# A change to a kernel

A Trainium2 kernel in raw Bass. Each change is traced through the code before it is run; then its result is given, and at the end why.

## The inputs

The reference program's inputs, by name, type and shape:

~~~text
L0_attn_x: float32 [4, 1024, 128]
L0_attn_w_qkv: float32 [384, 128]
L0_attn_b_qkv: float32 [384]
L0_attn_w_lepe: float32 [128, 1, 3]
L0_attn_b_lepe: float32 [128]
L0_ffn_g_shared: float32 [128]
L0_ffn_W1_s: float32 [2, 128, 512]
L0_ffn_b1_s: float32 [2, 512]
L0_ffn_W2_s: float32 [2, 512, 128]
L0_ffn_b2_s: float32 [2, 128]
L0_ffn_g_routed: float32 [128]
L0_ffn_W1_r: float32 [8, 128, 512]
L0_ffn_b1_r: float32 [8, 512]
L0_ffn_W2_r: float32 [8, 512, 128]
L0_ffn_b2_r: float32 [8, 128]
L0_ffn_centroids: float32 [128, 8]
~~~

## The kernel

This version passes the check below. Parts that the changes do not touch are left out, as marked.

~~~python
import concourse.bass as bass
from concourse import mybir
from contextlib import ExitStack
P = 128
C = 128
B, T = 4, 1024
NTOK = B * T
TILES = NTOK // P
BT = T // P
H, D = 16, 8
HG, J = 4, 4
GF = J * D
HID = 512
HT = HID // P
ES, ER = 2, 8
E = ES + ER
TOPK = 2
ROUTED = TOPK * NTOK // 512 + ER - 1
CH = 512
NCH = NTOK // CH
CT = CH // P
B1_AT, B2_AT = HID, HID + HT
W2_ROW = HID + HT + C
SCALE = float(D) ** -0.5
LN_EPS = 1e-5
RMS_EPS = 1.1920929e-07
F32 = mybir.dt.float32
F32R = mybir.dt.float32r
ALU = mybir.AluOpType
ACT = mybir.ActivationFunctionType
AX = mybir.AxisListType
def wait_apart(eng, sem, value, passed):
    eng.wait_ge(sem, value)
    eng.sem_inc(passed, 1)
class Chain:
    def __init__(self, eng, sem, base=0, passed=None):
        self.eng, self.sem, self.base, self.n, self.passed = eng, sem, base, 0, passed
    def did(self, ins):
        ins.then_inc(self.sem, 1)
        self.n += 1
        return ins
    def settle(self, apart=False):
        self.eng.wait_ge(self.sem, self.base + self.n)
        if apart:
            self.eng.sem_inc(self.passed, 1)
def prologue(nc, keep, ffn, io, psum):
    QT = BT
    STEPS = 6
    ZERO = ROUTED * C
    with ExitStack() as ctx:
        def sb(name, shape, dt=F32):
            return ctx.enter_context(nc.sbuf_tensor(name, shape, dt))
        def sem(name):
            return ctx.enter_context(nc.semaphore(name))
# ... lines 55 to 103 left out
        def _(sp):
            x_v = io["x"].rearrange("b (t p) c -> b p t c", p=P)
            for b in range(B):
                sp.dma_start(x_q[:, b, :, :], x_v[b, :, :, :]).then_inc(x_in[b], 16)
                if b == 0:
                    sp.dma_start(ident[:, :], io["ident"]).then_inc(const_in, 16)
                    sp.dma_start(gains[:, :], io["gains"]).then_inc(const_in, 16)
                    sp.dma_start(cent[:, :], io["cent"]).then_inc(const_in, 16)
                    sp.dma_start(ffn["rank"][:, :, :], io["rank"]).then_inc(const_in, 16)
            sp.dma_start(w1_in[:, :, :], io["w1"][:, 0:ES, :]).then_inc(w1_ld, 16)
            for k in ("before", "ones", "steps", "places"):
                sp.dma_start(ffn[k][:, :], io[k]).then_inc(count_in, 16)
            sp.dma_start(ffn["w2s"][:, :, :], io["w2"][:, 0:ES, :]).then_inc(ffn_in, 16)
            for k in ("wv", "cols", "gain_r"):
                sp.dma_start(ffn[k][:, :], io[k]).then_inc(ffn_in, 16)
            sp.wait_ge(zero_ok, 1)
            rows = ZERO // C
            blank = io["slots"].rearrange("(g p r) c -> g p (r c)", p=P, r=rows)
            for g in range(ROUTED * CH // (P * rows)):
                sp.dma_start(blank[g, :, :], zero[:, :]).then_inc(zero_st, 16)
            sp.wait_ge(zero_st, 16 * (ROUTED * CH // (P * rows)))
            sp.wait_ge(ffn_in, 64)
            sp.wait_ge(count_in, 64)
        @block.gpsimd
        def _(pool):
            nc.gpsimd.memset(zero[:, :], 0.0).then_inc(zero_ok, 1)
        @block.vector
        def _(dve):
            def batch(b):
                own_steps = Chain(dve, own, b * STEPS, passed)
                xb = x_q[:, b, :, :]
                dve.wait_ge(x_in[b], 16)
                for t in range(QT):
                    last = nc.vector.bn_stats(st[:, t, :], xb[:, t, :])
                own_steps.did(last)
                if b > 0:
                    low_parts(b - 1)
                own_steps.settle(apart=True)
                for t in range(QT):
                    last = nc.vector.bn_aggr(mv[:, t, :], st[:, t, :])
                own_steps.did(last)
                own_steps.settle()
                nc.vector.tensor_scalar(var_eps[:, :], mv[:, :, 1], LN_EPS, None, ALU.add).then_inc(var_ok, 1)
                dve.wait_ge(var_ok, b + 1)
                own_steps.did(nc.vector.reciprocal(rvar[:, :], var_eps[:, :]))
                own_steps.settle()
                own_steps.did(nc.vector.tensor_tensor(ms[:, :], mv[:, :, 1], rvar[:, :], ALU.mult))
                own_steps.settle()
                nc.vector.tensor_scalar(ms_eps[:, :], ms[:, :], RMS_EPS, None, ALU.add).then_inc(ms_ok, 1)
                dve.wait_ge(sd_ok, b + 1)
                own_steps.did(nc.vector.reciprocal(rstd[:, :], sd[:, :]))
                dve.wait_ge(rms_ok, b + 1)
                if b > 0:
                    dve.wait_ge(xr_ok, QT * b)
                own_steps.did(nc.vector.reciprocal(rrms[:, :], rms[:, :]))
                own_steps.settle()
                dve.sem_inc(rrms_ok, 1)
                for t in range(QT):
                    nc.vector.tensor_scalar(acc[:, b * QT + t, :], xb[:, t, :], mv[:, t, 0:1], rstd[:, t:t + 1],
                                            ALU.subtract, ALU.mult).then_inc(xn_ok, 1)
                assert own_steps.n == STEPS
            def low_parts(b):
                for h in range(2):
                    cols = slice(b * T + h * CH, b * T + (h + 1) * CH)
                    dve.wait_ge(xr_hi, 2 * b + h + 1)
                    nc.vector.scalar_tensor_tensor(ffn["xrl"][:, cols], tr_r[h][:, :], gains[:, 0:1],
                                                   ffn["xrh"][:, cols].bitcast(F32),
                                                   ALU.mult, ALU.subtract).then_inc(xrT_out, 1)
            dve.wait_ge(const_in, 16 * 4)
            for b in range(B):
                batch(b)
            for e in range(ES):
                dve.wait_ge(w1_hi, e + 1)
                nc.vector.tensor_tensor(ffn["w1l"][:, e, :], w1_in[:, e, :], ffn["w1h"][:, e, :].bitcast(F32),
                                        ALU.subtract).then_inc(w1_lo, 1)
            low_parts(B - 1)
        @block.scalar
        def _(act):
            act.wait_ge(const_in, 16 * 4)
            for b in range(B):
                act.wait_ge(var_ok, b + 1)
                nc.scalar.activation(sd[:, :], var_eps[:, :], ACT.Sqrt).then_inc(sd_ok, 1)
                act.wait_ge(ms_ok, b + 1)
                nc.scalar.activation(rms[:, :], ms_eps[:, :], ACT.Sqrt).then_inc(rms_ok, 1)
                act.wait_ge(rrms_ok, b + 1)
                for t in range(QT):
                    act.wait_ge(xn_ok, QT * b + t + 1)
                    nc.scalar.activation(xr_all[:, b * QT + t, :], acc[:, b * QT + t, :], ACT.Copy,
                                         scale=rrms[:, t:t + 1]).then_inc(xr_ok, 1)
                for h in range(2):
                    act.wait_ge(xnT_full, 2 * b + h + 1)
                    nc.scalar.activation(xnT[:, b * T + h * CH:b * T + (h + 1) * CH], tr_n[h][:, :],
                                         ACT.Copy).then_inc(xnT_out, 1)
                for h in range(2):
                    act.wait_ge(xrT_full, 2 * b + h + 1)
                    nc.scalar.activation(ffn["xrh"][:, b * T + h * CH:b * T + (h + 1) * CH], tr_r[h][:, :],
                                         ACT.Copy, scale=gains[:, 0:1]).then_inc(xr_hi, 1)
                if b == 1:
                    act.wait_ge(w1_ld, 16)
                    for e in range(ES):
                        nc.scalar.activation(ffn["w1h"][:, e, :], w1_in[:, e, :], ACT.Copy).then_inc(w1_hi, 1)
            act.wait_ge(logit_ok, 1)
            nc.scalar.activation(ffn["th"][:, :, :], logit[:, 0:TILES * ER].rearrange("p (t e) -> p t e", e=ER),
                                 ACT.Tanh, scale=0.5).then_inc(th_ok, 1)
            act.wait_ge(th_ok, 1)
        @block.tensor
        def _(pe):
            pe.wait_ge(const_in, 16 * 4)
            for b in range(B):
                for h in range(2):
                    pe.wait_ge(xn_ok, QT * b + 4 * (h + 1))
                    if b > 0:
                        pe.wait_ge(xnT_out, 2 * (b - 1) + h + 1)
                    for k in range(4):
                        last = nc.tensor.transpose(tr_n[h][:, k * P:(k + 1) * P], acc[:, b * QT + 4 * h + k, :],
                                                   ident[:, :])
                    last.then_inc(xnT_full, 1)
                for h in range(2):
                    pe.wait_ge(xr_ok, QT * b + 4 * (h + 1))
                    if b > 0:
                        pe.wait_ge(xrT_out, 2 * (b - 1) + h + 1)
                    for k in range(4):
                        last = nc.tensor.transpose(tr_r[h][:, k * P:(k + 1) * P], xr_all[:, b * QT + 4 * h + k, :],
                                                   ident[:, :])
                    last.then_inc(xrT_full, 1)
                pe.wait_ge(xnT_out, 2 * b + 2)
                for t in range(b * BT, (b + 1) * BT):
                    last = nc.tensor.matmul(logit[:, t * ER:(t + 1) * ER], xnT[:, t * P:(t + 1) * P], cent[:, :],
                                            start=True, stop=True)
            last.then_inc(logit_ok, 1)
def experts(nc, keep, ffn, io, psum):
    SHARED = NCH
    UNITS = SHARED + ROUTED
    LAG = 2
    HB = 4
    COUNT_AT, CONV_AT, TURN_AT = 4, 0, 5
    CONV_IN = {2: 0, 3: 1, 5: 2, 7: 3}
    SPARE, DEEP = 2, 3
    with ExitStack() as ctx:
        def sb(name, shape, dt=F32):
            return ctx.enter_context(nc.sbuf_tensor(name, shape, dt))
        def sem(name):
            return ctx.enter_context(nc.semaphore(name))
# ... lines 247 to 260 left out
        hit = sb("hit", [P, TILES, ER])
        pick = [sb(f"pick{i}", [P, TILES, ER]) for i in range(TOPK)]
        both = sb("both", [P, TILES, ER])
        part = sb("part", [P, TILES, ER])
        best = sb("best", [P, TILES])
        total = sb("total", [P, TILES])
        rtotal = sb("rtotal", [P, TILES])
        of_tile = sb("of_tile", [P, ER, TILES])
        running = sb("running", [P, ER, TILES])
        upto = sb("upto", [P, ER])
        count = sb("count", [P, ER])
        over = sb("over", [P, ER, BT])
        blocks = sb("blocks", [P, ER])
        blocks_upto = sb("blocks_upto", [P, ER])
        moved = sb("moved", [P, ER])
        past = sb("past", [P, ROUTED, ER])
        which = sb("which", [P, ROUTED])
        slot = sb("slot", [P, TILES, ER])
        slot_f = [sb(f"slot_f{i}", [P, TILES]) for i in range(TOPK)]
        nil = sb("nil", [P, TILES * ER])
        hid_ps = psum[0:HB]
        y_ps = psum[4:6]
        aux = [psum[6], psum[7]]
        passed = sem("f_passed")
        route = sem("f_route")
        both_ok = sem("f_both_ok")
        rank_full = sem("f_rank_full")
        listed = sem("f_listed")
        placed = sem("f_placed")
        ready = sem("f_ready")
        moved_in = sem("f_moved_in")
        x_in = [sem(f"f_x_in{i}") for i in range(DEEP)]
        w1_in = [sem(f"f_w1_in{i}") for i in range(DEEP)]
        w2_in = [sem(f"f_w2_in{i}") for i in range(DEEP)]
        aux_full = sem("f_aux_full")
        x_hi_ok = sem("f_x_hi_ok")
        x_lo_ok = sem("f_x_lo_ok")
        w_hi_ok = sem("f_w_hi_ok")
        w_lo_ok = sem("f_w_lo_ok")
        hid_full = sem("f_hid_full")
        gelu_ok = sem("f_gelu_ok")
        down_ok = sem("f_down_ok")
        y_out = sem("f_y_out")
        y_st = [sem(f"f_y_st{i}") for i in range(SPARE)]
        v_full = sem("f_v_full")
        v_ok = sem("f_v_ok")
        conv_own = sem("f_conv_own")
        conv_ok = sem("f_conv_ok")
        turn_full = sem("f_turn_full")
        turn_ok = sem("f_turn_ok")
        ident, xnT, acc, lep = keep["ident"], keep["xnT"], keep["acc"], keep["lep"]
        wv, cols = ffn["wv"], ffn["cols"]
        block = ctx.enter_context(nc.Block())
        def of(u):
            return ES * HT if u < SHARED else HT
        def hids_before(u):
            return ES * HT * min(u, SHARED) + HT * max(0, u - SHARED)
        def steps():
            return [(u, q) for u in range(UNITS) for q in range(of(u))]
        def next_at(u, q):
            return SHARED - 1 <= u < UNITS - 1 and q == (of(u) - 1 if u < SHARED else of(u) - 3)
        def batch_at(u, q, at):
            return CONV_IN.get(u) if q == at else None
        @block.sync
        def _(sp):
            x_v = io["slots"].rearrange("(k t p) c -> k p t c", p=P, t=CT)
            y_v = io["answers"].rearrange("(k t p) c -> k p t c", p=P, t=CT)
            e_now = [None] * DEEP
            def load_first(k):
                i = k % DEEP
                e_now[i] = sp.value_load(keep["expert"][0:1, k:k + 1], min_val=0, max_val=ER - 1)
                if k >= DEEP:
                    sp.wait_ge(x_lo_ok, k - DEEP + 1)
                    sp.wait_ge(w_lo_ok, k - DEEP + 1)
                sp.dma_start(w_raw[i][:, :], io["w1"][:, bass.ds(e_now[i] + ES, 1), :].rearrange("p a n -> p (a n)"))\
                  .then_inc(w1_in[i], 16)
                if k == 0:
                    sp.wait_ge(moved_in, 16 * TOPK * TILES)
                sp.dma_start(x_tok[i][:, :, :], x_v[k, :, :, :]).then_inc(x_in[i], 16)
            def load_second(k):
                i = k % DEEP
                if k >= DEEP:
                    sp.wait_ge(down_ok, hids_before(SHARED + k - DEEP + 1))
                    sp.wait_ge(y_out, SHARED + k - DEEP + 1)
                sp.dma_start(w_2[i][:, :], io["w2"][:, bass.ds(e_now[i] + ES, 1), :].rearrange("p a n -> p (a n)"))\
                  .then_inc(w2_in[i], 16)
            def store(k):
                sp.wait_ge(y_out, SHARED + k + 1)
                sp.dma_start(y_v[k, :, :, :], y_tok[k % SPARE][:, :, :]).then_inc(y_st[k % SPARE], 16)
            sp.wait_ge(listed, 1)
            for k in range(ROUTED + DEEP):
                if k < ROUTED:
                    load_first(k)
                if 1 <= k <= ROUTED:
                    load_second(k - 1)
                if k >= DEEP:
                    store(k - DEEP)
            for i in range(SPARE):
                sp.wait_ge(y_st[i], 16 * ((ROUTED + SPARE - 1 - i) // SPARE))
        @block.gpsimd
        def _(pool):
            pool.wait_ge(placed, 1)
            for t in range(TILES):
                for k in range(TOPK):
                    nc.gpsimd.indirect_dma_start(out=io["slots"], out_offset=bass.IndirectOffsetOnAxis(
                        ap=keep["slot"][:, k, t:t + 1], axis=0), in_=ffn["xr_all"][:, t, :], in_offset=None)\
                      .then_inc(moved_in, 16)
            pool.wait_ge(moved_in, 16 * TOPK * TILES)
        @block.tensor
        def _(pe):
            pe.sem_inc(passed, 1)
            def prepare(k):
                pe.wait_ge(x_in[k % DEEP], 16 * (k // DEEP + 1))
                if k == 0:
                    pe.wait_ge(turn_ok, 2 * B)
                elif k == 1:
                    pe.wait_ge(turn_ok, 2 * B)
                if k >= 2:
                    pe.wait_ge(x_lo_ok, k - 1)
                for t in range(CT):
                    last = nc.tensor.transpose(aux[k % 2][:, t * P:(t + 1) * P], x_tok[k % DEEP][:, t, :],
                                               ident[:, :])
                last.then_inc(aux_full, 1)
            def up(u, q):
                n = hids_before(u) + q
                bank = hid_ps[n % HB]
                if n >= HB:
                    pe.wait_ge(gelu_ok, n - HB + 1)
                if u < SHARED:
                    e, m = q // HT, slice(q % HT * P, (q % HT + 1) * P)
                    toks = slice(u * CH, (u + 1) * CH)
                    wh, wl, xh, xl = (ffn["w1h"][:, e, m], ffn["w1l"][:, e, m],
# ... lines 393 to 405 left out
            def down(u, q):
# ... lines 407 to 419 left out
                for t in range(CT):
                    last = nc.tensor.matmul(bank[:, t * P:(t + 1) * P], hidden[n % HB][:, t * P:(t + 1) * P], w2,
                                            start=q == 0 and t == 0, stop=q == of(u) - 1, skip_group_check=True)
                last.then_inc(down_ok, 1)
            def count():
                pe.wait_ge(both_ok, 1)
                flat = both[:, :, :].rearrange("p t e -> p (t e)")
                for i, lhs in enumerate(("before", "ones")):
                    nc.tensor.matmul(aux[i][:, 0:TILES * ER], ffn[lhs][:, :], flat, start=True, stop=True)\
                      .then_inc(rank_full, 1)
            def v_product(b):
                if b == 0:
                    pe.wait_ge(placed, 1)
                if b > 0:
                    pe.wait_ge(turn_ok, 2 * b)
                for h in range(2):
                    nc.tensor.matmul(aux[h][:, :], wv[:, :], xnT[:, b * T + h * CH:b * T + (h + 1) * CH],
                                     start=True, stop=True).then_inc(v_full, 1)
            def turn(b):
                pe.wait_ge(conv_ok, b + 1)
                pe.wait_ge(v_ok, 2 * b + 2)
                for h in range(2):
                    for t in range(CT):
                        last = nc.tensor.transpose(aux[h][:, t * P:(t + 1) * P],
                                                   lepe[:, (h * CT + t) * P:(h * CT + t + 1) * P], ident[:, :])
                    last.then_inc(turn_full, 1)
            order = steps()
            for i in range(len(order) + LAG):
                if i < len(order):
                    u, q = order[i]
                    up(u, q)
                    if u == 0 and q == COUNT_AT:
                        count()
                    if batch_at(u, q, CONV_AT) is not None:
                        v_product(CONV_IN[u])
                    if batch_at(u, q, TURN_AT) is not None:
                        turn(CONV_IN[u])
                    if next_at(u, q):
# ... lines 458 to 461 left out
        def _(act):
            order = steps()
            def split(k):
                i = k % SPARE
                act.wait_ge(w1_in[k % DEEP], 16 * (k // DEEP + 1))
                if k >= SPARE:
                    act.wait_ge(hid_full, hids_before(SHARED + k - SPARE + 1))
                nc.scalar.activation(w_hi[i][:, :], w_raw[k % DEEP][:, :], ACT.Copy).then_inc(w_hi_ok, 1)
                act.wait_ge(aux_full, k + 1)
                nc.scalar.activation(x_hi[i][:, :], aux[k % 2][:, :], ACT.Copy,
                                     scale=ffn["gain_r"][:, 0:1]).then_inc(x_hi_ok, 1)
            for n, (u, q) in enumerate(order):
                if u < SHARED:
                    bias = ffn["w2s"][:, q // HT, B1_AT + q % HT:B1_AT + q % HT + 1]
                else:
                    k = u - SHARED
                    bias = w_2[k % DEEP][:, B1_AT + q:B1_AT + q + 1]
                    if q == 0:
                        act.wait_ge(w2_in[k % DEEP], 16 * (k // DEEP + 1))
                act.wait_ge(hid_full, n + 1)
                if n >= HB:
                    act.wait_ge(down_ok, n - HB + 1)
                nc.scalar.activation(hidden[n % HB][:, :], hid_ps[n % HB][:, :], ACT.Gelu, bias=bias)\
                  .then_inc(gelu_ok, 1)
                if batch_at(u, q, CONV_AT + 1) is not None:
                    b = CONV_IN[u]
                    for h in range(2):
                        act.wait_ge(v_full, 2 * b + h + 1)
                        if b > 0:
                            act.wait_ge(conv_ok, b)
                        nc.scalar.activation(v_pad[:, 1 + h * CH:1 + (h + 1) * CH], aux[h][:, :],
                                             ACT.Identity, bias=cols[:, 4:5]).then_inc(v_ok, 1)
                if next_at(u, q):
                    split(u + 1 - SHARED)
        @block.vector
        def _(dve):
            nc.vector.memset(nil[:, :], 0.0).then_inc(ready, 1)
            dve.wait_ge(ready, 1)
            def over_experts(m):
                return m.rearrange("p (t a) -> p t a", a=1).broadcast_to([P, TILES, ER])
            r = Chain(dve, route)
            def step(ins):
                r.did(ins)
                r.settle()
                return ins
            step(nc.vector.tensor_scalar(score[:, :, :], ffn["th"][:, :, :], 0.5, 0.5, ALU.mult, ALU.add))
            for k in range(TOPK):
                src = score if k == 0 else left
                step(nc.vector.reduce_max(best[:, :], src[:, :, :], axis=AX.X))
                step(nc.vector.tensor_tensor(hit[:, :, :], src[:, :, :], over_experts(best[:, :]), ALU.is_ge))
                step(nc.vector.tensor_tensor(hit[:, :, :], hit[:, :, :], ffn["rank"][:, :, :], ALU.mult))
                step(nc.vector.reduce_max(best[:, :], hit[:, :, :], axis=AX.X))
                step(nc.vector.tensor_tensor(pick[k][:, :, :], hit[:, :, :], over_experts(best[:, :]), ALU.is_equal))
                if k == 0:
# ... lines 516 to 556 left out
                step(nc.vector.tensor_copy(keep["slot"][:, k, :], slot_f[k][:, :]))
# ... lines 558 to 568 left out
            def over_tiles(m):
                return m.rearrange("p (a c) -> p a c", a=1).broadcast_to([P, CT, C])
# ... lines 571 to 585 left out
            def split(k):
                i = k % SPARE
                dve.wait_ge(w_hi_ok, k + 1)
                nc.vector.tensor_tensor(w_lo[i][:, :], w_raw[k % DEEP][:, :], w_hi[i][:, :].bitcast(F32),
                                        ALU.subtract).then_inc(w_lo_ok, 1)
                dve.wait_ge(x_hi_ok, k + 1)
                nc.vector.scalar_tensor_tensor(x_lo[i][:, :], aux[k % 2][:, :], ffn["gain_r"][:, 0:1],
                                               x_hi[i][:, :].bitcast(F32),
                                               ALU.mult, ALU.subtract).then_inc(x_lo_ok, 1)
# ... lines 595 to 607 left out
            def take_turned(b):
                for h in range(2):
                    dve.wait_ge(turn_full, 2 * b + h + 1)
                    nc.vector.tensor_copy(lep[:, b * BT + h * CT:b * BT + (h + 1) * CT, :],
                                          aux[h][:, :].rearrange("p (t c) -> p t c", c=C)).then_inc(turn_ok, 1)
# ... lines 613 to 623 left out
def attention(nc, keep, io, psum):
    N = B * HG
    KT = T // P
    QH = T // CH
    SLOTS = QH * KT * J
    GROUPS = QH * KT
    HALVES = 2 * KT * J
    SB, MB = 3, 3
    W = 3 * GF
    ROWS = 32
    HI0, SECOND, THIRD, SHIFT = 0, D, 2 * D, 3 * D
    ROUNDS = 10
    LEAD = 45
    FRONT_STEPS, POOL_OUT = 12, 1
    POOL_STEPS = FRONT_STEPS + QH * POOL_OUT
    AT_SHIFT1, AT_QKV, AT_K, AT_Q, AT_SHIFT0, AT_LAST_OUT = 23, (13, 17), (3, 5), (9, 11), 54, 7
    GATHER_AT, ADD_AT, TANH_AT = 0, 8, 28
    with ExitStack() as ctx:
        def sb(name, shape, dt=F32):
            return ctx.enter_context(nc.sbuf_tensor(name, shape, dt))
        def sem(name):
            return ctx.enter_context(nc.semaphore(name))
# ... lines 646 to 670 left out
        picked = [sb(f"picked{i}", [P, KT, C]) for i in range(TOPK)]
# ... lines 672 to 709 left out
        picked_in = sem("a_picked_in")
# ... lines 711 to 718 left out
        def items(eng, body):
            for n in range(-2, N + 1):
                body(n, n % 2)
        def batch_of(n):
            return n // HG if 0 <= n < N and n % HG == 0 else None
        def has(n):
            if type(n) is not int:
                return True, True, True
            return 0 <= n < N, 0 <= n + 1 < N, n + 2 < N
        def after(n):
            return type(n) is not int or 1 <= n <= N
        def front(eng, api, f, par, own):
            eng.wait_ge(exp_f_ok, f + 1)
            wait_apart(eng, pre_ok, 2 * (f + 1), passed)
            qk = pre[:, :, 0:2 * GF]
            flat = feat[:, :, :, :].rearrange("p t j d -> p t (j d)")
            own.did(api.tensor_scalar(flat, qk, 0.0, None, ALU.max))
            own.did(api.tensor_scalar(expd[:, :, :], expd[:, :, :], 1.0, None, ALU.min))
            api.tensor_copy(v_raw[par][:, :, :, :].rearrange("p t j d -> p t (j d)"),
                            pre[:, :, 2 * GF:W]).then_inc(front_ok, 1)
# ... lines 739 to 751 left out
            own.settle(apart=True)
            if not (type(f) is int and f < 2):
                wait_apart(eng, raw_ok, 4 * (f - 1), passed)
            st = stage[par]
# ... lines 756 to 766 left out
        def turn(par, k):
            return k + 1 + (par == 0 and k < 2)
        def lone(n, s):
            return s - (SLOTS - LEAD) if type(n) is int and n == N - 1 and s >= SLOTS - LEAD else None
        def score_bank(n, par, s):
            if lone(n, s) is not None and lone(n, s) % (SB + MB) < MB:
                return m_ps[lone(n, s) % (SB + MB)]
            return s_ps[(s + par) % SB]
        def ahead(n, par, s):
            a, m, f = has(n)
            if s < SLOTS - LEAD:
                return (n, par, s + LEAD) if a else None
            return (n + 1, 1 - par, s + LEAD - SLOTS) if m else None
        def rounds_before(n):
            if type(n) is int and n < 1:
                return sum(len(schedule(i)) for i in range(-2, n))
            if type(n) is not int or n <= N - 2:
                return rounds_before(0) + ROUNDS * n - 1
            return rounds_before(n - 1) + len(schedule(n - 1))
        def round_bank(n, r):
            return psum[r] if r < len(psum) else shared_ps
        def schedule(n):
# ... lines 789 to 802 left out
            return [(*r, i) for i, r in enumerate(sorted(out, key=lambda r: r[0]))]
        def at(n, slot):
            return [(kind, part, rounds_before(n) + i) for s, kind, part, i in schedule(n) if s == slot]
        @block.sync
        def _(sp):
            for dst, src in ((w_all, "wqkv"), (bias, "bqkv"), (cosine, "cosine"), (sine, "sine")):
                sp.dma_start(dst[:, :, :], io[src]).then_inc(w_in if dst is w_all else const_in, 16)
            x_v = io["x"].rearrange("b (t p) c -> b p t c", p=P)
            out_v = io["out"].rearrange("b (h t p) (g f) -> p b g h t f", p=P, t=CT, f=GF)
            def body(n, par):
                a, m, f = has(n)
                b = batch_of(n + 1)
                if b is not None:
                    if b > 0:
                        sp.wait_ge(silu_ok, b)
                    sp.dma_start(x_b[:, :, :], x_v[b, :, :, :]).then_inc(x_b_in, 16)
                if m:
                    wait_apart(sp, raw_ok, 4 * (n + 1) + 4, passed)
                    if after(n):
                        sp.wait_ge(s_full, SLOTS * n)
                        sp.wait_ge(max_full, HALVES * n)
                    if n < 1:
                        sp.wait_ge(mask_ok, 2 * (n + 2))
                    for j in range(J):
                        rows = slice(j * ROWS, j * ROWS + SHIFT)
                        sp.dma_start(q_mask[1 - par][rows, j, :].bitcast(F32),
                                     q_raw[1 - par][rows, :].bitcast(F32)).then_inc(qmask_in[1 - par], 16)
                    for j in range(J):
                        sp.dma_start(k_mask[1 - par][j * ROWS:(j + 1) * ROWS, j, :].bitcast(F32),
                                     k_raw[1 - par][j * ROWS:(j + 1) * ROWS, :].bitcast(F32)).then_inc(kmask_in[1 - par], 16)
                if after(n):
                    store(n - 1, 1)
                if a:
                    place_shift(n, par, 1)
                    store(n, 0)
                if m:
                    place_shift(n + 1, 1 - par, 0)
            def place_shift(m, par, h):
                wait_apart(sp, shift_t_ok, 2 * m + h + 1, passed)
                sp.wait_ge(qmask_in[par], 16 * J * (m // 2 + 1))
                for j in range(J):
                    rows = slice(j * ROWS + SHIFT, j * ROWS + SHIFT + 2)
                    src = shift_t[h][j * 2 * CT:(j + 1) * 2 * CT, :].bitcast(F32)
                    sp.dma_start(q_raw[par][rows, h * CH:(h + 1) * CH].bitcast(F32),
                                 src).then_inc(shift_in[h], 16)
            def store(n, h):
                wait_apart(sp, res_ok, 2 * n + h + 1 + 2, passed)
                dst = out_v[:, bass.ds(n // HG, 1), bass.ds(n % HG, 1), h, :, :]
                sp.dma_start(dst.rearrange("p b g t f -> p (b g t) f"), result[h][:, :, :]).then_inc(res_st[h], 16)
            items(sp, body)
            for h in range(2):
                sp.wait_ge(res_st[h], 16 * (N + 1))
        @block.gpsimd
        def _(pool):
            pool.sem_inc(res_ok, 2)
            for i in range(2):
                pool.sem_inc(res_st[i], 16)
            for i in range(2):
                nc.gpsimd.memset(v_st[i][:, :, :, D:D + 1], 1.0).then_inc(v_pad_ok, 1)
                nc.gpsimd.memset(v_st[i][:, :, :, D + 1:ROWS], 0.0).then_inc(v_pad_ok, 1)
            for mask in (q_mask[0], k_mask[0]):
                nc.gpsimd.memset(mask[:, :, :].bitcast(F32), 0.0).then_inc(mask_ok, 1)
            pool.wait_ge(const_in, 48)
            def values(m, par):
                if not (type(m) is int and m < 2):
                    pool.wait_ge(pv_ok, GROUPS * (m - 1) + 2)
                wait_apart(pool, front_ok, 3 * m + 1, passed)
                nc.gpsimd.tensor_copy(v_st[par][:, :, :, 0:D].rearrange("p t j d -> p (t j) d"),
                                      v_raw[par][:, :, :, :].rearrange("p t j d -> p (t j) d")).then_inc(v_st_ok, 1)
            def gather(b):
                if b > 0:
                    pool.wait_ge(added, KT * TOPK * b)
                for k in range(TOPK):
                    for t in range(KT):
                        nc.gpsimd.indirect_dma_start(out=picked[k][:, t, :], out_offset=None, in_=io["answers"],
                                                     in_offset=bass.IndirectOffsetOnAxis(
                                                         ap=keep["slot"][:, k, b * KT + t:b * KT + t + 1], axis=0))\
                          .then_inc(picked_in, 16)
            def silu(b):
                ts = slice(b * KT, (b + 1) * KT)
                own = Chain(pool, silu_own, 3 * b)
                pool.wait_ge(tanh_ok, b + 1)
                own.did(nc.gpsimd.tensor_scalar(tanh_b[:, :, :], tanh_b[:, :, :], 0.5, 0.5, ALU.mult, ALU.add))
                own.settle()
                own.did(nc.gpsimd.tensor_tensor(acc[:, ts, :], acc[:, ts, :], tanh_b[:, :, :], ALU.mult))
                own.settle()
                own.did(nc.gpsimd.tensor_tensor(lep[:, ts, :], lep[:, ts, :], acc[:, ts, :], ALU.mult))
                own.settle()
                pool.wait_ge(x_b_in, 16 * (b + 1))
                nc.gpsimd.tensor_tensor(lep[:, ts, :], lep[:, ts, :], x_b[:, :, :], ALU.add).then_inc(silu_ok, 1)
                pool.wait_ge(silu_ok, b + 1)
            def combine(n, par, h, base):
                own = Chain(pool, pool_own, base, passed)
                pool.wait_ge(attn_ok, 2 * n + h + 1)
                if not (type(n) is int and n == 0):
                    pool.wait_ge(res_st[h], 16 * (n + 1))
                a_v = attn[h][:, :, :, :].rearrange("p t j d -> p t (j d)")
                ts = slice((n // HG) * KT + h * CT, (n // HG) * KT + (h + 1) * CT)
                fs = slice((n % HG) * GF, (n % HG + 1) * GF)
                gate = acc[:, ts, fs]
                own.did(nc.gpsimd.tensor_tensor(result[h][:, :, :], a_v, gate, ALU.mult))
                own.settle()
                nc.gpsimd.tensor_tensor(result[h][:, :, :], result[h][:, :, :],
                                        lep[:, ts, fs], ALU.add).then_inc(res_ok, 1)
            def own_front(n):
                return has(n)[2] and not (type(n) is int and n == -2)
            def steps_of(n):
                a, m, f = has(n)
                return POOL_OUT * (after(n) + a) + FRONT_STEPS * own_front(n)
            def steps_before(n):
                if type(n) is int and n < 1:
                    return sum(steps_of(i) for i in range(-2, n))
                if type(n) is not int or n <= N - 2:
                    return steps_before(0) + POOL_STEPS * n - POOL_OUT
                return steps_before(n - 1) + steps_of(n - 1)
            def body(n, par):
                a, m, f = has(n)
                base = steps_before(n)
                if type(n) is int and n == -1:
                    for mask in (q_mask[1], k_mask[1]):
                        nc.gpsimd.memset(mask[:, :, :].bitcast(F32), 0.0).then_inc(mask_ok, 1)
                if after(n):
                    combine(n - 1, 1 - par, 1, base)
                    base = base + POOL_OUT
                if own_front(n):
                    front(pool, nc.gpsimd, n + 2, par, Chain(pool, pool_own, base, passed))
                    base = base + FRONT_STEPS
                if m:
                    values(n + 1, 1 - par)
                if batch_of(n) is not None:
                    silu(batch_of(n))
                if batch_of(n + 1) is not None:
                    gather(batch_of(n + 1))
                if a:
                    combine(n, par, 0, base)
                    base = base + POOL_OUT
            items(pool, body)
        @block.tensor
        def _(pe):
            pe.wait_ge(stage_ok, 5)
            pe.wait_ge(v_pad_ok, 4)
            pe.sem_inc(pv_ok, 2)
            def score(n, par, s):
                qh, kt, j = s // (KT * J), s // J % KT, s % J
                if s == 0:
                    pe.wait_ge(kmask_in[par], 16 * J * (n // 2 + 1))
                if s in (0, SLOTS // 2):
                    pe.wait_ge(shift_in[qh], 16 * J * (n + 1))
                if lone(n, s) is None:
                    pe.wait_ge(exp_ok, SLOTS * n + turn(par, s))
                elif lone(n, s) < MB:
                    pe.wait_ge(max_ok, HALVES * (n + 3) + MB)
                else:
                    pe.wait_ge(exp_ok, SLOTS * n + s + 1 - MB)
                nc.tensor.matmul(score_bank(n, par, s)[:, :], k_mask[par][:, j, kt * P:(kt + 1) * P],
                                 q_raw[par][:, qh * CH:(qh + 1) * CH], start=True, stop=True).then_inc(s_full, 1)
            def weigh(n, par, g):
                kt = g % KT
                if g == 0:
                    pe.wait_ge(v_st_ok, n + 1)
                if kt == 0:
                    pe.wait_ge(pv_out, QH * n + g // KT + 1)
                pe.wait_ge(exp_ok, SLOTS * n + J * (g + 1) + SB)
                for j in range(J):
                    last = nc.tensor.matmul(pv_ps[j * ROWS:(j + 1) * ROWS, :], v_st[par][:, kt, j, :],
                                            prob[g % 2][:, j, :], start=kt == 0, stop=kt == KT - 1)
                last.then_inc(pv_ok, 1)
            def maxima(m, par, k):
                qt, j, kh = k // 2 // J, k // 2 % J, k % 2
                if k == 0:
                    pe.wait_ge(qmask_in[par], 16 * J * (m // 2 + 1))
                    pe.wait_ge(raw_ok, 4 * (m + 1))
                pe.wait_ge(max_ok, HALVES * (m + 2) + turn(par, k))
                nc.tensor.matmul(m_ps[(k + par) % MB][:, :], q_mask[par][:, j, qt * P:(qt + 1) * P],
                                 k_raw[par][:, kh * CH:(kh + 1) * CH], start=True, stop=True).then_inc(max_full, 1)
            def rounds(n, par, slot):
                for kind, part, r in at(n, slot):
                    bank = round_bank(n, r)
                    if kind == "qkv" and n == -2:
# ... lines 982 to 995 left out
                    for t in range(CT):
                        tile = part * CT + t
                        if kind == "qkv":
                            last = nc.tensor.matmul(bank[:, t * W:(t + 1) * W], xnT[:, (f // HG * KT + tile) * P:(f // HG * KT + tile + 1) * P],
                                                    w_all[:, f % HG, :], start=True, stop=True)
                            continue
                        dst = bank[:, t * P:(t + 1) * P]
                        if kind == "out":
                            last = nc.tensor.transpose(dst, pv_sb[:, t * P:(t + 1) * P], ident[:, :])
                            continue
                        st = stage[1 - par]
                        heads = slice(J, 2 * J) if kind == "k" else slice(0, J)
                        last = nc.tensor.matmul(dst, st[:, tile, heads, :].rearrange("p j r -> p (j r)"),
                                                ident_r[:, :], start=True, stop=True)
                    last.then_inc(round_full, 1)
            def body(n, par):
                a, m, f = has(n)
                for s in range(SLOTS):
                    if a:
                        score(n, par, s)
                    if ahead(n, par, s):
                        maxima(*ahead(n, par, s))
                    if a and s % J == 2 and s > J:
                        weigh(n, par, s // J - 1)
                    if s == 2 and after(n):
                        weigh(n - 1, 1 - par, GROUPS - 1)
                    rounds(n, par, s)
            items(pe, body)
        @block.scalar
        def _(act):
            act.sem_inc(exp_ok, SB)
            def soften(n, par, s):
                qh, kt, j = s // (KT * J), s // J % KT, s % J
                if j == 0:
                    act.wait_ge(pv_ok, GROUPS * n + s // J + 1)
                act.wait_ge(s_full, SLOTS * n + s + 1)
                nc.scalar.activation(prob[s // J % 2][:, j, :], score_bank(n, par, s)[:, :], ACT.Exp, scale=SCALE)\
                  .then_inc(exp_ok, 1)
            def rounds(n, par, slot):
                for kind, part, r in at(n, slot):
                    bank = round_bank(n, r)
                    if kind == "qkv" and part == 1:
                        act.wait_ge(pre_ok, 2 * (n + 3))
                        if not (type(n) is int and n < -1):
                            act.wait_ge(front_ok, 3 * (n + 2))
                        nc.scalar.activation(expd[:, :, :], pre[:, :, 0:2 * GF], ACT.Exp).then_inc(exp_f_ok, 1)
                    if kind == "shift":
                        m = n + (part == 0)
                        act.wait_ge(round_full, r + 1)
                        if not (type(m) is int and m == 0):
                            act.wait_ge(shift_in[part], 16 * J * m)
                        nc.scalar.activation(shift_t[part][:, :], bank[0:J * 2 * CT, 0:P], ACT.Copy).then_inc(shift_t_ok, 1)
                        act.wait_ge(shift_t_ok, 2 * m + part + 1)
                        act.sem_inc(round_free, 1)
                    if kind in ("k", "q"):
                        act.wait_ge(round_full, r + 1)
                        if kind == "k" and after(n):
                            act.wait_ge(max_full, HALVES * n)
                            act.wait_ge(kmask_in[1 - par], 16 * J * ((n + 1) // 2))
                        if kind == "q" and after(n):
                            act.wait_ge(s_full, SLOTS * n)
                            act.wait_ge(qmask_in[1 - par], 16 * J * ((n + 1) // 2))
                        nc.scalar.activation({"k": k_raw, "q": q_raw}[kind][1 - par][:, part * CH:(part + 1) * CH],
                                             bank[:, :], ACT.Copy).then_inc(raw_ok, 1)
                        act.wait_ge(raw_ok, 4 * (n + 1) + 2 * (kind == "q") + part + 1)
                        act.sem_inc(round_free, 1)
            def body(n, par):
                a, m, f = has(n)
                for s in range(SLOTS):
                    if a:
                        soften(n, par, s)
                    if s == TANH_AT and batch_of(n) is not None:
                        b = batch_of(n)
                        act.wait_ge(added, KT * TOPK * (b + 1))
                        if b > 0:
                            act.wait_ge(silu_ok, b)
                        nc.scalar.activation(tanh_b[:, :, :], acc[:, b * KT:(b + 1) * KT, :], ACT.Tanh,
                                             scale=0.5).then_inc(tanh_ok, 1)
                    rounds(n, par, s)
            items(act, body)
        @block.vector
        def _(dve):
# ... lines 1078 to 1086 left out
            def largest(m, par, k):
# ... lines 1088 to 1092 left out
                if (k + 1) % (HALVES // 2) == 0:
# ... lines 1094 to 1105 left out
                    nc.vector.tensor_tensor(lo, whole, hi.bitcast(F32), ALU.subtract).then_inc(shift_ok, 1)
            def rounds(n, par, slot):
                for kind, part, r in at(n, slot):
                    bank = round_bank(n, r)
# ... lines 1110 to 1132 left out
            def add_picked(b, i):
                k, t = i // KT, i % KT
                if i == 0:
                    dve.wait_ge(picked_in, 16 * KT * TOPK * (b + 1))
                if i == KT:
                    dve.wait_ge(added, KT * TOPK * b + KT)
                tile = b * KT + t
                nc.vector.scalar_tensor_tensor(acc[:, tile, :], picked[k][:, t, :], keep["gate"][:, k, tile:tile + 1],
                                               acc[:, tile, :], ALU.mult, ALU.add).then_inc(added, 1)
            def take_values(n, h):
                dve.wait_ge(pv_ok, GROUPS * n + (h + 1) * KT + 2)
                nc.vector.tensor_copy(pv_sb[:, :], pv_ps[:, :]).then_inc(pv_out, 1)
# ... lines 1145 to 1159 left out
def build(nc, io):
    with ExitStack() as ctx:
        keep = {
            "ident": ctx.enter_context(nc.sbuf_tensor("ident", [P, P], F32)),
            "xnT": ctx.enter_context(nc.sbuf_tensor("xnT", [P, NTOK], F32)),
            "acc": ctx.enter_context(nc.sbuf_tensor("acc", [P, TILES, C], F32)),
            "lep": ctx.enter_context(nc.sbuf_tensor("lep", [P, TILES, C], F32)),
            "gate": ctx.enter_context(nc.sbuf_tensor("gate", [P, TOPK, TILES], F32)),
            "slot": ctx.enter_context(nc.sbuf_tensor("slot_i", [P, TOPK, TILES], mybir.dt.uint32)),
            "expert": ctx.enter_context(nc.sbuf_tensor("expert", [P, ROUTED], mybir.dt.int32)),
        }
        io["slots"] = nc.dram_tensor("slots", [ROUTED * CH, C], F32).ap()
        io["answers"] = nc.dram_tensor("answers", [ROUTED * CH, C], F32).ap()
        with ExitStack() as c2:
            psum = [c2.enter_context(nc.psum_tensor(f"ps{i}", [P, 512], F32)) for i in range(8)]
            ffn = {k: c2.enter_context(nc.sbuf_tensor(k, [P, NTOK], F32R)) for k in ("xrh", "xrl")}
            ffn |= {k: c2.enter_context(nc.sbuf_tensor(k, [P, ES, HID], F32R)) for k in ("w1h", "w1l")}
# ... lines 1177 to 1179 left out
            ffn |= {k: c2.enter_context(nc.sbuf_tensor(k, [P, *n], F32)) for k, n in small.items()}
            prologue(nc, keep, ffn, io, psum)
            experts(nc, keep, ffn, io, psum)
        with ExitStack() as c3:
            psum = [c3.enter_context(nc.psum_tensor(f"pa{i}", [P, 512], F32)) for i in range(8)]
            attention(nc, keep, io, psum)
def kernel(**inputs):
# ... lines 1187 to 1192 left out
    def lay(x):
        return np.ascontiguousarray(x)
# ... lines 1195 to 1201 left out
    def table(f):
        return lay(f(ang).astype(np.float32).reshape(BT, P, D // 2).transpose(1, 0, 2))
# ... lines 1204 to 1227 left out
    io = {k: nc.dram_tensor(f"in_{k}", v.shape, mybir.dt.from_np(v.dtype), kind="ExternalInput").ap()
          for k, v in arrays.items()}
    io["out"] = nc.dram_tensor("out", (B, T, C), F32, kind="ExternalOutput").ap()
# ... lines 1231 to 1234 left out
~~~

## The check

Each version is built for the chip and then run in the instruction-level simulator with its race detector on. The run must end, and the outputs must be finite and agree with the reference within bounds. A version can fail by a data race, a semaphore race, a deadlock, NaN or inf, wrong values, a read of memory that it has not written, or a refusal by the build. The simulator fills memory that was never written with NaN and refuses most reads of bytes that still belong to an earlier tile. The race detector takes semaphore waits and drains, with what follows from them, as order. Queue order serves between TensorE's matmuls and transposes, except in the row-tile case below; on another engine it does not order a compute instruction's write after an earlier compute instruction's read, whatever the distance. It also counts as data races, when nothing orders them, two engines on one PSUM bank and 32-partition quadrant, reads included; two matmuls from different row tiles of one tiling mode into one bank and quadrant; and two Pool instructions in which different Q7 cores both read or both write the same 16 partitions, the cores being counted from each operand's start partition. A wait on an engine's compute instruction covers its earlier compute instructions. Most reads of SBUF or PSUM bytes last written under another tensor's name are refused, padding included.

## Change 1, to the kernel above

~~~diff
--- before.py
+++ after.py
@@ -288,7 +288,7 @@
         listed = sem("f_listed")
         placed = sem("f_placed")
         ready = sem("f_ready")
-        moved_in = sem("f_moved_in")
+        moved_in = [sem(f"f_moved_in{i}") for i in range(TOPK)]
         x_in = [sem(f"f_x_in{i}") for i in range(DEEP)]
         w1_in = [sem(f"f_w1_in{i}") for i in range(DEEP)]
         w2_in = [sem(f"f_w2_in{i}") for i in range(DEEP)]
@@ -335,7 +335,8 @@
                 sp.dma_start(w_raw[i][:, :], io["w1"][:, bass.ds(e_now[i] + ES, 1), :].rearrange("p a n -> p (a n)"))\
                   .then_inc(w1_in[i], 16)
                 if k == 0:
-                    sp.wait_ge(moved_in, 16 * TOPK * TILES)
+                    for j in range(TOPK):
+                        sp.wait_ge(moved_in[j], 16 * TILES)
                 sp.dma_start(x_tok[i][:, :, :], x_v[k, :, :, :]).then_inc(x_in[i], 16)
             def load_second(k):
                 i = k % DEEP
@@ -362,10 +363,13 @@
             pool.wait_ge(placed, 1)
             for t in range(TILES):
                 for k in range(TOPK):
+                    if t > 0:
+                        pool.wait_ge(moved_in[k], 16 * t)
                     nc.gpsimd.indirect_dma_start(out=io["slots"], out_offset=bass.IndirectOffsetOnAxis(
                         ap=keep["slot"][:, k, t:t + 1], axis=0), in_=ffn["xr_all"][:, t, :], in_offset=None)\
-                      .then_inc(moved_in, 16)
-            pool.wait_ge(moved_in, 16 * TOPK * TILES)
+                      .then_inc(moved_in[k], 16)
+            for k in range(TOPK):
+                pool.wait_ge(moved_in[k], 16 * TILES)
         @block.tensor
         def _(pe):
             pe.sem_inc(passed, 1)
@@ -869,15 +873,23 @@
                 wait_apart(pool, front_ok, 3 * m + 1, passed)
                 nc.gpsimd.tensor_copy(v_st[par][:, :, :, 0:D].rearrange("p t j d -> p (t j) d"),
                                       v_raw[par][:, :, :, :].rearrange("p t j d -> p (t j) d")).then_inc(v_st_ok, 1)
-            def gather(b):
+            def gather(b, first, last):
                 if b > 0:
                     pool.wait_ge(added, KT * TOPK * b)
-                for k in range(TOPK):
-                    for t in range(KT):
-                        nc.gpsimd.indirect_dma_start(out=picked[k][:, t, :], out_offset=None, in_=io["answers"],
-                                                     in_offset=bass.IndirectOffsetOnAxis(
-                                                         ap=keep["slot"][:, k, b * KT + t:b * KT + t + 1], axis=0))\
-                          .then_inc(picked_in, 16)
+                for i in range(first, last):
+                    k, t = i // KT, i % KT
+                    nc.gpsimd.indirect_dma_start(out=picked[k][:, t, :], out_offset=None, in_=io["answers"],
+                                                 in_offset=bass.IndirectOffsetOnAxis(
+                                                     ap=keep["slot"][:, k, b * KT + t:b * KT + t + 1], axis=0))\
+                      .then_inc(picked_in, 16)
+                    if i % 2 == 1:
+                        pool.wait_ge(picked_in, 16 * (KT * TOPK * b + i + 1))
+            def gathers(n):
+                if n == -1:
+                    gather(0, 0, KT * TOPK)
+                elif n % HG > 0 and n // HG + 1 < B:
+                    cuts = (0, 6, 10, KT * TOPK)
+                    gather(n // HG + 1, cuts[n % HG - 1], cuts[n % HG])
             def silu(b):
                 ts = slice(b * KT, (b + 1) * KT)
                 own = Chain(pool, silu_own, 3 * b)
@@ -931,8 +943,7 @@
                     values(n + 1, 1 - par)
                 if batch_of(n) is not None:
                     silu(batch_of(n))
-                if batch_of(n + 1) is not None:
-                    gather(batch_of(n + 1))
+                gathers(n)
                 if a:
                     combine(n, par, 0, base)
                     base = base + POOL_OUT
~~~

### Trace

1. The diff, hunk by hunk.
 - Hunk 1: `moved_in` goes from one semaphore to a list of `TOPK` = 2, named `f_moved_in0` and `f_moved_in1`.
 - Hunk 2: in `load_first(0)` SP waits on both, each for `16 * TILES` = 512, in place of one wait for 1024.
 - Hunk 3: the scatter into `io["slots"]` gains a wait `moved_in[k] >= 16 * t` before each DMA with t > 0, increments `moved_in[k]`, and ends with two waits for 512.
 - Hunk 4: `gather(b)` becomes `gather(b, first, last)` over the flat index i, with a wait on `picked_in` after every odd i. A new `gathers(n)` picks which part to issue. Buffers: `picked[k]`, `io["answers"]`, `keep["slot"]`.
 - Hunk 5: `body` calls `gathers(n)` for every n, where it used to call `gather` only when `batch_of(n + 1)` is not None.

2. Constants. B = 4, T = 1024, P = 128, so TILES = 32. In `attention`, KT = 8 and HG = 4. N = B * HG = 16, and KT * TOPK = 16.

3. Scatter semaphores, first trips. At t = 0, k = 0 and k = 1 there is no wait, and one DMA is issued on each semaphore. At t = 1, k = 0, Pool waits `moved_in[0] >= 16`. Exactly one DMA has been issued on it, so 16 is its full count. A middle trip, t = 16, k = 1, waits for 256 with 16 DMAs issued on `moved_in[1]`. The last, t = 31, waits for 496 with 31 issued. Every wait equals the sum of what was issued on that semaphore, so no later DMA's partial increments can meet it. The final waits ask for 512 with 32 issued each.

4. Does any user of `moved_in` still treat it as one semaphore? The printed users are SP in `load_first`, which now indexes it, and Pool. SP's 512 + 512 covers all 64 scatters before `x_tok[0]` reads `slots`. Pool waits for `placed` first and then only on its own DMAs. SP's wait is met by Pool's DMAs alone, and the hunk adds Pool no wait on SP, so no new cycle forms there. One more semaphore is small.

5. Gather order within a full batch. `k, t = i // KT, i % KT` gives i = 0..7 as k = 0, t = 0..7 and i = 8..15 as k = 1, t = 0..7. This is the order of the old nested loops. The destination `picked[k][:, t, :]` and the offsets `b * KT + t` are unchanged, so the operands stay legal.

6. Call `gathers(-1)`: the first branch gives `gather(0, 0, 16)`. On its own, after i = 1 the wait is 16 * 2 = 32 with two DMAs issued. After i = 15 it is 256 with sixteen issued, which matches the DVE's `picked_in` wait of 16 * 8 * 2 * 1 = 256 for b = 0.

7. Calls for n = 1, 2, 3: `n % HG` is 1, 2, 3 and `n // HG + 1` is 1, giving `gather(1, 0, 6)`, `gather(1, 6, 10)` and `gather(1, 10, 16)`. All cuts are even, so each part ends on a wait. With 16 DMAs from batch 0 counted, the wait after i = 5 is 16 * 22 with 22 issued. After i = 9 it is 16 * 26, and after i = 15 it is 512. These balance. For n = 13, 14, 15, `n // HG + 1` = 4 is not below B, so nothing is issued. For n = 16, `n % HG` = 0, so nothing.

8. What does the remaining value of n do? `items` runs `for n in range(-2, N + 1)`, so the first call is `body(-2, 0)`. `gathers(n)` is called without a condition. In `gathers(-2)`, `n == -1` is false. The second test is `n % HG > 0 and n // HG + 1 < B`. In Python -2 % 4 = 2, which is above 0. -2 // 4 = -1, and -1 + 1 = 0 is below 4. The branch is taken. b is 0, and the cuts are `cuts[1]` = 6 and `cuts[2]` = 10, so the call is `gather(0, 6, 10)`. The old condition, `batch_of(-1)`, was None and issued nothing here.

9. Trace `gather(0, 6, 10)`. b > 0 is false, so there is no wait on `added`. At i = 6 a DMA to `picked[0][:, 6, :]` is issued. At i = 7 a DMA to `picked[0][:, 7, :]` is issued. Then `i % 2 == 1` holds, and Pool executes `pool.wait_ge(picked_in, 16 * (KT * TOPK * b + i + 1))` = 16 * 8 = 128. Two DMAs have been issued, for a full total of 32. The six DMAs the formula assumes, i = 0..5, are only issued by `gathers(-1)`, later on the same Pool stream.

10. Can another increment lift `picked_in` to 128? The only printed increment is the one in `gather`, on Pool. The start-up `sem_inc` lines on Pool seed `res_ok` and `res_st`, not `picked_in`. The DVE's wait for `16 * KT * TOPK * (b + 1)` equals exactly sixteen DMAs per batch in the earlier code, which fits a zero start. Lines left out around the DVE cannot be read, but a hidden seed of 96 would make that DVE wait pass before its data.

11. Is Pool sure to get there? At n = -2, `after` is false, and `own_front(-2)` is false by its explicit test. `m` needs 0 <= -1, so it is false. `batch_of(-2)` is None, and `a` is false. Before the items Pool runs four memsets into `v_st` and two into masks, seeds semaphores, and waits `const_in >= 48`, which SP's three table loads meet. Pool therefore reaches `gathers(-2)` first and stops at the wait for 128.

12. Consequences for the rest. Pool never makes the `q_mask[1]` and `k_mask[1]` memsets at n = -1. Those give `mask_ok` 3 and 4, and SP at n = 0 waits `mask_ok >= 4`. `values(0, 0)` never runs either, so `v_st_ok` stays 0 and PE's `weigh` with `v_st_ok >= 1` never passes. No other engine feeds `picked_in`, so the kernel cannot end.

13. Could a race come before that? The two early gathers read `io["answers"]` and `keep["slot"]`, produced in the `experts` block, where SP ends with waits on `y_st`. They write distinct tiles of `picked[0]`, which only `add_picked` reads, behind a wait of 256. Nothing else printed touches those bytes at that time. The scatter part only gained waits.

14. Weighing. The scatter hunk and the cuts for n >= 1 balance. The negative index n = -2 slips through the modulo test and leaves Pool waiting for 128 on a semaphore that can only reach 32. This holds on every schedule and is met at the first item of `attention`. The forecast is a hang.

Verdict before the run: it deadlocks (chance of passing: 3 in 100).

### Result

The version deadlocked.

~~~text
DeadlockException: Deadlock detected!
simulate(): machine quiescent with 18 timeline(s) still parked — deadlock:
  core 0 I-11984: parked on SemWait { wait: SyncWait { sync_type: semaphore, id: 170, ant_name: Some("a_round_full"), wait_mode: sem_ge_imm, wait_value: Some(10), wait_reg: None }, receive_overhead_ns: 8 }
  core 0 I-14996: parked on SemWait { wait: SyncWait { sync_type: semaphore, id: 181, ant_name: Some("a_max_full"), wait_mode: sem_ge_imm, wait_value: Some(50), wait_reg: None }, receive_overhead_ns: 7 }
  core 0 I-4203: parked on SemWait { wait: SyncWait { sync_type: semaphore, id: 176, ant_name: Some("a_raw_ok"), wait_mode: sem_ge_imm, wait_value: Some(8), wait_reg: None }, receive_overhead_ns: 0 }
[cut]
~~~

## Trying a fix

Steps 8 to 10 found this fault: `gathers(-2)` stops Pool. `a_raw_ok` at 8 fits SP or PE waiting for item 1, whose `front` Pool never reaches; `a_round_full` at 10 and `a_max_full` at 50 are likely downstream. Only positive n may take the second branch.

~~~diff
--- before.py
+++ after.py
@@ -888,5 +888,5 @@
                 if n == -1:
                     gather(0, 0, KT * TOPK)
-                elif n % HG > 0 and n // HG + 1 < B:
+                elif n > 0 and n % HG > 0 and n // HG + 1 < B:
                     cuts = (0, 6, 10, KT * TOPK)
                     gather(n // HG + 1, cuts[n % HG - 1], cuts[n % HG])
~~~

With n = -2 excluded, batch 0 is issued once at n = -1 and its waits run from 32 to 256. Batch 1 follows at n = 1, 2, 3, after `added` reaches 16 in item 0, and ends at 512 before item 4 needs it. The remaining risk is a cycle through the left-out DVE lines or a race which the early stop hid, but the printed counts balance, so a pass is likely. Chance of passing: 91 in 100.

The patched version passed the check.

The run confirms that the deadlock is gone and that the check finds no second fault behind it; the patched version was not run on a chip. The patch cures the fault and gives up nothing of the change. It does not settle which engine held each printed wait: the readings of `a_round_full` and `a_max_full` are guesses at left-out lines, marked likely. `n >= 0` would do as well, or a guard at the call in `body`.

## Why change 1 failed

The deciding rule comes from the code: a wait cannot pass when it asks for more increments than can be issued without passing it. Before the change, `batch_of` returned None for any n outside `0 <= n < N`, so no gather was issued at n = -2, and `gather` held no wait on `picked_in`. A chip would hang too (not run), as the Trainium skill's guide to debugging hangs lists unsatisfiable semaphore waits as a cause.

The trace in hindsight. The forecast was right. Step 8 decided it, by evaluating the modulo and floor division at n = -2; step 9 gave the count. Recounted: 496 at t = 31 in the scatter, and 352, 416 and 512 for the batch 1 cuts, all hold. Step 10 rested partly on left-out DVE lines, where a seed of `picked_in` could have hidden; the run of the patched version, which changes only the call at n = -2, settles that doubt. Step 12 did not list Pool's missing `front` for item 1. The patched version keeps the scatter waits and the cuts for n >= 1, and it passed.

To carry over. When a call guarded by a helper that rejects out-of-range items becomes unconditional with its own `%` and `//` tests, evaluate those tests at every index that the helper rejected, negative or past the end, and count the increments that can arrive, from any engine, without passing each new wait.
